# A change to a kernel

A Trainium2 kernel in raw Bass. Each change is traced through the code before it is run; then its result is given, and at the end why.

## The inputs

From the reference program:

~~~python
kernel_name = 'mk_cond_resid_d2_seqx_r8_5d1e61'
~~~

The reference program's inputs, by name, type and shape:

~~~text
x: float32 [32, 32, 512]
itok_Bx16_0_63: int32 [32, 16]
itok_B_207_1644: int32 [32]
itok_B_0_7: int32 [32]
L0_cond_Wq: float32 [4096, 512]
L0_cond_Wk: float32 [1024, 512]
L0_cond_Wv: float32 [1024, 512]
L0_cond_Wo: float32 [512, 4096]
L0_cond_q_norm_w: float32 [128]
L0_cond_k_norm_w: float32 [128]
L0_cond_k_cache: float32 [64, 32, 8, 128]
L0_cond_v_cache: float32 [64, 32, 8, 128]
L1_cond_W: float32 [512, 512]
L1_cond_Wr: float32 [8, 512]
L1_cond_A: float32 [8, 16, 512]
L1_cond_B: float32 [8, 512, 16]
~~~

## The kernel

This version passes the check below. Parts that the changes do not touch are left out, as marked.

~~~python
from contextlib import ExitStack
import concourse.bass as bass
from concourse import mybir
ALU = mybir.AluOpType
ACT = mybir.ActivationFunctionType
AX = mybir.AxisListType
F32 = mybir.dt.float32
F32R = mybir.dt.float32r
I32 = mybir.dt.int32
BF16 = mybir.dt.bfloat16
P = 128
BATCH, SEQ, HID = 32, 32, 512
D, HQ, HK = 128, 32, 8
PAGES, PSIZE, NPP = 64, 32, 16
L = NPP * PSIZE
REP = HQ // HK
GK = 2
GROUPS = HK // GK
TILES = BATCH * SEQ // P
ROWS = P // SEQ
PAIRS = ROWS * GK
KC = HID // P
LC = L // P
PPC = P // PSIZE
KEYS = L + SEQ
SLOTS = 4
HALVES = 10
PARTS = GROUPS * HALVES + 4
NBLK = 3
GQ = GK * REP
TOKENS_CACHED = PAGES * PSIZE
SCALE = 1.0 / float(D) ** 0.5
EPS = 1e-6
BIG = 1e30
# ... lines 35 to 49 left out
def program(nc, xT, x, kv, wqkv, wo, block_table, seqlens, lang, qw, kw, inv_freq, w1T, aT, bT, out, y_dram):
    mask_dram = nc.dram_tensor("mask_rows", (BATCH, KEYS), BF16, kind="Internal").ap()
    ctx = ExitStack()
    with ctx:
        sb = lambda n, s, d=F32: ctx.enter_context(nc.sbuf_tensor(n, s, d))
        pb = lambda n, s: ctx.enter_context(nc.psum_tensor(n, s, F32))
        sem = lambda n: ctx.enter_context(nc.semaphore(n))
        w_hi = sb("w_hi", [P, NBLK, KC, 512], F32R)
        w_lo = sb("w_lo", [P, NBLK, KC, 512], F32R)
# ... lines 59 to 61 left out
        x_raw = sb("x_raw", [P, KC, P])
        x_hi = sb("x_hi", [P, KC, P], F32R)
        x_lo = sb("x_lo", [P, KC, P], F32R)
        raw = sb("raw", [P, 512])
        rope_u = sb("rope_u", [P, 512])
        rope_v = sb("rope_v", [P, 512])
        squares = sb("squares", [P, 512], BF16)
# ... lines 69 to 75 stand in the diff
        qT_hi = sb("qT_hi", [P, GK, ROWS, REP, SEQ], F32R)
        qT_lo = sb("qT_lo", [P, GK, ROWS, REP, SEQ], F32R)
        kv_rows = sb("kv_rows", [P, ROWS, LC, 2 * GK * D])
        kT = sb("kT", [P, SLOTS, 2, KEYS], F32R)
        k_new = sb("k_new", [P, ROWS, GK, 2, SEQ], F32R)
        soft = sb("soft", [P, 2 * KEYS + 2 * (L + P)])
        scores = soft[:, 0:2 * KEYS].rearrange("p (a n) -> p a n", a=2)
        probs = soft[:, 2 * KEYS:].rearrange("p (a n) -> p a n", a=2)
# ... lines 84 to 86 left out
        pT = sb("pT", [P, L + P])
        oT_hi = sb("oT_hi", [P, GQ, P], F32R)
        oT_lo = sb("oT_lo", [P, GQ, P], F32R)
        mask = sb("mask", [P, ROWS, KEYS], BF16)
        y_tile = sb("y_tile", [P, HID])
        ident = sb("ident", [P, P])
        cos = sb("cos", [P, TILES, D // 2])
        sin = sb("sin", [P, TILES, D // 2])
        table = sb("table", [P, 4, D])
        norm_w = sb("norm_w", [P, 2, D])
        warm = sb("warm", [P, 1])
        minus_half = sb("minus_half", [P, REP])
        half_pi = sb("half_pi", [P, 1])
        row_i = sb("row_i", [BATCH, 1], I32)
        row_f = sb("row_f", [BATCH, 1])
# ... lines 102 to 104 left out
        row_base = sb("row_base", [P, BATCH * LC])
        step_idx = sb("step_idx", [P, ROWS * LC], I32)
        expert = sb("expert", [P, E_])
        SX = pb("SX", [P, 1024])
        PT = pb("PT", [P, 1024])
        O = pb("O", [P, 512])
# ... lines 111 to 117 stand in the diff
                 "kT_done kT_hi_ready kT_ready mask_made mask_stored mask0_in mask1_in "
                 "s_done min_ready exp_done rden_ready probs_ready "
                 "pT_done pT_ready pv_done o_hi_ready o_ready y_done "
                 "l1_turned l1_thi l1_tlo l1_h l1_hcopy l1_g l1_e l1_gh l1_ghT l1_ghThi l1_ghTlo "
                 "l1_base l1_sum l1_out trig_w step_idx_ready base_ready warm").split()
        sm = {n: sem(n) for n in names}
        kv_in = [sem(f"kv{b}_in") for b in range(ROWS)]
        l1_y_in = [sem(f"l1_y{b}_in") for b in range(ROWS)]
        freq = y_tile[:, 288:288 + D // 2]
        seq_i = y_tile.bitcast(I32)[:, 352:352 + BATCH]
        lang_i = y_tile.bitcast(I32)[:, 384:384 + BATCH]
# ... lines 129 to 133 left out
        pair_gt = rope_u[:, :].rearrange("p (t e f) -> p t e f", t=TILES, e=E_)
        pair_eq = rope_v[:, :].rearrange("p (t e f) -> p t e f", t=TILES, e=E_)
# ... lines 136 to 150 left out
        wide = [SX[:, 0:512], SX[:, 512:1024], PT[:, 0:512], PT[:, 512:1024], O[:, :], KT[:, :]]
        narrow = [PROJ, MISC]
        y_turned = lambda t: lambda c: (wo_hi[:, t, c * P:(c + 1) * P], wo_lo[:, t, c * P:(c + 1) * P])
        SX_AT = 512 - 9 * SEQ
# ... lines 155 to 161 stand in the diff
        L1_LO_AT = ((6, 2), (6, 3), (6, 6), (6, 7))
        WO_FIRST = 2 * NBLK
        def half_parts(m):
            if m < WO_FIRST:
# ... lines 166 to 185 left out
        key_index = rope_v[:, :]
        BLOCK_AT = (1, 3, 5)
        L1_SUB = 10
        def next_tile(g, t):
            return (g + 1, 0) if isinstance(t, int) and t == TILES - 1 else (g, t + 1)
        def table_parts(t):
            c, s = ((a[:, t, :] if isinstance(t, int) else a[:, bass.ds(t, 1), :].rearrange("p a n -> p (a n)"))
# ... lines 193 to 201 left out
        def _(sp):
# ... lines 203 to 207 left out
            def load_half(g, m):
                src = (wqkv[bass.ds(g * NBLK + m // 2, 1), :, :] if m < WO_FIRST
# ... lines 210 to 217 left out
            def load_l1(m):
                sp.wait_ge(sm["w_lo_ready"], GROUPS * HALVES + m - 1)
                if m < 2:
                    dst, src = stage[:, m, :, :], w1T.rearrange("p (c n) -> p c n", c=KC)[:, 2 * m:2 * m + 2, :]
                else:
                    dst, src = l1_stage(m), aT.rearrange("p (c n) -> p c n", c=KC) if m == 2 else bT[:, :]
                sp.dma_start(dst, src).then_inc(sm["stage1_in" if m % 2 else "stage0_in"], 16)
            def load_x(i, tn):
                sp.wait_ge(sm["x_ready"], i)
                sp.nop(nofuse=True)
                sp.dma_start(x_raw[:, :, :], xT[bass.ds(tn, 1), :, :].rearrange("a p n -> p (a n)")
                             .rearrange("p (c n) -> p c n", c=KC)).then_inc(sm["xT_in"], 16)
            def load_mask(i, t, half):
# ... lines 231 to 233 left out
                sp.dma_start(mask[:, 2 * half:2 * half + 2, :].rearrange("p b n -> p (b n)"),
                             rows.to_broadcast([P, 2 * KEYS])).then_inc(sm["mask1_in" if half else "mask0_in"], 16)
            sp.dma_start(pages_i, block_table.to_broadcast([P, BATCH * NPP])).then_inc(sm["bt_in"], 16)
            sp.dma_start(x_raw[:, :, :], xT[0, :, :].rearrange("p (c n) -> p c n", c=KC)).then_inc(sm["xT_in"], 16)
# ... lines 238 to 240 left out
            sp.wait_ge(sm["mask_made"], 1)
            sp.dma_start(mask_dram[:, :], y_tile.bitcast(BF16)[0:BATCH, 0:KEYS]).then_inc(sm["mask_stored"], 16)
# ... lines 243 to 246 left out
            for half in range(2):
                sp.dma_start(mask[:, 2 * half:2 * half + 2, :].rearrange("p b n -> p (b n)"),
                             mask_dram[2 * half:2 * half + 2, :].rearrange("(a b) n -> a (b n)", a=1)
                             .to_broadcast([P, 2 * KEYS])).then_inc(sm["mask1_in" if half else "mask0_in"], 16)
            sp.wait_ge(sm["x_ready"], 1)
            sp.dma_start(x_raw[:, :, :], xT[1, :, :].rearrange("p (c n) -> p c n", c=KC)).then_inc(sm["xT_in"], 16)
# ... lines 253 to 255 left out
            sp.wait_ge(sm["trig"], 2 + ROWS)
            def body(g, t, final):
                i = g * TILES + t
                fixed = isinstance(t, int)
                last = final and fixed and t == TILES - 1
# ... lines 261 to 268 left out
                sp.dma_start(y_tile[:, :], y_rows[bass.ds(t, 1), :, :].rearrange("a p n -> p (a n)")
# ... lines 270 to 273 left out
                if not last:
# ... lines 275 to 284 left out
                if not last:
# ... lines 286 to 295 left out
                if last:
                    for b in range(ROWS):
                        n = 1 if b == ROWS - 1 else 2
# ... lines 299 to 304 left out
                sp.dma_start(y_rows[bass.ds(t, 1), :, :].rearrange("a p n -> p (a n)"), y_tile[:, :]
# ... lines 306 to 308 left out
            for t in range(TILES):
                sp.wait_ge(sm["l1_sum"], t + 1)
                sp.dma_start(out_rows[t, :, :], y_all[:, t, :]).then_inc(sm["l1_out"], 16)
            sp.wait_ge(sm["l1_out"], 16 * TILES)
# ... lines 313 to 325 stand in the diff
                mm = three_pass(PROJ[:, :], xs, lambda c: (w_hi[:, k, c, :], w_lo[:, k, c, :]), n, first, KC - 1)
                if first + n == KC:
                    mm.then_inc(sm["proj_done"], 1)
            def turn_keys(i, p):
                b, h = p // GK, p % GK
                n = i * PAIRS + p
                if h == 0:
                    pe.wait_ge(kv_in[b], (i + 1) * 16 * LC)
                if not (isinstance(n, int) and n == 0):
                    pe.wait_ge(sm["kT_ready"], n)
# ... lines 336 to 352 stand in the diff
            def score(i, p):
                b, h = p // GK, p % GK
                n = i * PAIRS + p
                if p < GK:
# ... lines 357 to 366 left out
            def turn_probs(i, p):
                b = p // GK
                pe.wait_ge(sm["probs_ready"], i * PAIRS + p + 1)
                for c in range(LC):
                    nc.tensor.transpose(PT[:, c * P:(c + 1) * P], probs[:, p % 2, c * P:(c + 1) * P], ident[:, :])
                nc.tensor.transpose(PT[:, L:L + P], probs[:, p % 2, new_rows(b)], ident[:, :]
                                    ).then_inc(sm["pT_done"], 1)
            def weigh(i, p):
                b, h = p // GK, p % GK
                pe.wait_ge(sm["pT_ready"], i * PAIRS + p + 1)
                pe.wait_ge(sm["o_ready"], CREDIT + i * PAIRS + p)
                if p == 0:
                    pe.wait_ge(sm["v_own_ready"], i + 1)
                cols = slice(h * D, (h + 1) * D)
                for c in range(LC):
                    nc.tensor.matmul(O[:, 0:P], kv_rows[:, b, c, GK * D + h * D:GK * D + (h + 1) * D], pT[:, c * P:(c + 1) * P],
                                     start=c == 0, stop=False)
                nc.tensor.matmul(O[:, 0:P], v_own[:, b, cols], pT[:, L:L + P], start=False, stop=True
                                 ).then_inc(sm["pv_done"], 1)
            def project_out(i, h, part, wcount):
                first, n = part
                if h == 0 and first == 0:
                    pe.wait_ge(sm["y_added"], CREDIT + i)
                pe.wait_ge(sm["w_lo_ready"], wcount + 2 * h)
                pe.wait_ge(sm["o_ready"], CREDIT + i * PAIRS + PAIRS - GK + h + 1)
                mm = three_pass(MISC[:, :], lambda c: (oT_hi[:, c, :], oT_lo[:, c, :]),
                                lambda c: (wo_hi[:, c, :], wo_lo[:, c, :]), n, h * REP + first, GQ - 1)
                if h == GK - 1 and first + n == REP:
                    mm.then_inc(sm["y_done"], 1)
            pe.wait_ge(sm["ident_ready"], 2)
# ... lines 397 to 409 stand in the diff
            turn_q(0, 1)
            score(0, 1)
            def body(g, t, final):
                i = g * TILES + t
                fixed = isinstance(t, int)
                end_of_group = fixed and t == TILES - 1
                last = final and end_of_group
                wcount = g * HALVES + (HALVES if end_of_group else 0)
                fill = [[(0, c) for c in range(KC)], [(1, 0), (1, 1)], [(1, 2), (1, 3)],
                        [(2, 0), (2, 1)], [(2, 2), (2, 3)], [], [], []]
                for p in range(PAIRS):
                    turn_probs(i, p)
                    if p + 3 < PAIRS:
                        turn_keys(i, p + 3)
                    elif not last:
                        turn_keys(i + 1, p + 3 - PAIRS)
                    if p == PAIRS - 1:
                        project_out(i, 0, (0, REP // 2), g * HALVES + WO_FIRST + 2)
                    if p + 2 < PAIRS:
                        score(i, p + 2)
                    elif not last:
# ... lines 431 to 444 stand in the diff
            def turn_y(t):
                for c in range(KC):
                    tr = nc.tensor.transpose(wide[t % 6][:, c * P:(c + 1) * P], y_all[:, t, c * P:(c + 1) * P], ident[:, :])
                tr.then_inc(sm["l1_turned"], 1)
# ... lines 449 to 459 left out
            def turn_gh(t):
# ... lines 461 to 463 left out
                nc.tensor.transpose(narrow[t % 2][:, 0:P], gh[:, t, :], ident[:, :]).then_inc(sm["l1_ghT"], 1)
            def up(t):
                pe.wait_ge(sm["l1_ghTlo"], t + 1)
                ah, al = x_hi[:, t % 4, :], x_lo[:, t % 4, :]
# ... lines 468 to 499 left out
        def _(act):
            act.dma_start(seq_i[:, :], seqlens.to_broadcast([P, BATCH])).then_inc(sm["pos_in"], 16)
            act.dma_start(freq[:, :], inv_freq.to_broadcast([P, D // 2])).then_inc(sm["pos_in"], 16)
            act.dma_start(row_i[:, :], seqlens.rearrange("a b -> b a")).then_inc(sm["row_in"], 16)
            act.dma_start(norm_w[:, 0, :], qw.to_broadcast([P, D])).then_inc(sm["consts_in"], 16)
            act.dma_start(norm_w[:, 1, :], kw.to_broadcast([P, D])).then_inc(sm["consts_in"], 16)
            act.dma_start(lang_i[:, :], lang.to_broadcast([P, BATCH])).then_inc(sm["lang_in"], 16)
            def sines():
                act.wait_ge(sm["trig"], 2)
                nc.scalar.activation(cos[:, :, :], cos[:, :, :], ACT.Sin, bias=half_pi[:, 0:1], scale=-1.0
                                     ).then_inc(sm["const_ready"], 1)
                nc.scalar.activation(sin[:, :, :], sin[:, :, :], ACT.Sin).then_inc(sm["const_ready"], 1)
            def take_block(i, k):
                act.wait_ge(sm["sq_ready"], i * NBLK + k)
                act.wait_ge(sm["proj_done"], i * NBLK + k + 1)
                act.wait_ge(sm["uv_ready"], i * NBLK + k)
                if k == 0:
                    nc.scalar.activation(raw[:, 0:GK * D], PROJ[:, 0:GK * D], ACT.Copy)
                    act.wait_ge(sm["v_own_ready"], i)
                    nc.scalar.activation(v_next[:, :], PROJ[:, GK * D:512], ACT.Copy).then_inc(sm["raw_ready"], 1)
                else:
                    nc.scalar.activation(raw[:, :], PROJ[:, :], ACT.Copy).then_inc(sm["raw_ready"], 1)
            def square_block(i, k):
                act.wait_ge(sm["raw_ready"], i * NBLK + k + 1)
                act.wait_ge(sm["ms_ready"], i * NBLK + k)
                n = GK if k == 0 else REP
                for r in range(n):
                    sq = nc.scalar.activation(squares[:, r * D:(r + 1) * D], raw[:, r * D:(r + 1) * D], ACT.Square,
                                              accum_out=sumsq[:, k, r:r + 1])
                sq.then_inc(sm["sq_ready"], 1)
            def keep_v(i):
                act.wait_ge(sm["raw_ready"], i * NBLK + 1)
                act.wait_ge(sm["pv_done"], CREDIT + i * PAIRS)
                act.nop(nofuse=True)
                for b in range(ROWS):
                    rows = slice(b * SEQ, (b + 1) * SEQ)
                    kept = nc.scalar.activation(v_own[rows, b, :], v_next[rows, :], ACT.Copy)
                kept.then_inc(sm["v_own_ready"], 1)
            def take_kT(i, p):
                act.wait_ge(sm["kT_done"], i * PAIRS + p + 1)
                nc.scalar.activation(kT[:, p % SLOTS, 0, 0:L], KT[:, :], ACT.Copy).then_inc(sm["kT_hi_ready"], 1)
            def take_kT_new(i):
                act.wait_ge(sm["kT_new_done"], i + 1)
                act.wait_ge(sm["slots_ready"], 2 * i)
                nc.scalar.activation(k_new[:, :, :, 0, :].rearrange("p b h s -> p h b s"),
                                     K_NEW.rearrange("p (h b s) -> p h b s", h=GK, b=ROWS), ACT.Copy
                                     ).then_inc(sm["kT_new_hi_ready"], 1)
            def take_qT(i, h):
                act.wait_ge(sm["q_turned"], i * GK + h + 1)
                src = PROJ if h else MISC
                nc.scalar.activation(qT_hi[:, h, :, :, :].rearrange("p b r s -> p r b s"),
                                     src[:, :].rearrange("p (r b s) -> p r b s", r=REP, b=ROWS), ACT.Copy
                                     ).then_inc(sm["qT_hi_ready"], 1)
            def take_pT(i, p):
                act.wait_ge(sm["pT_done"], i * PAIRS + p + 1)
                nc.scalar.activation(pT[:, :], PT[:, 0:L + P], ACT.Copy).then_inc(sm["pT_ready"], 1)
            def exponent(i, p):
                act.wait_ge(sm["min_ready"], CREDIT + i * PAIRS + p + 1)
                nc.scalar.activation(probs[:, p % 2, 0:KEYS], scores[:, p % 2, :], ACT.Exp, bias=min_all[:, p:p + 1],
                                     scale=-1.0, accum_out=den[:, p:p + 1]).then_inc(sm["exp_done"], 1)
            def round_half(n, m, hi, src):
                act.wait_ge(sm["stage1_in" if m % 2 else "stage0_in"], (n // 2 + m // 2 + 1) * 16)
                nc.scalar.activation(hi, src, ACT.Copy).then_inc(sm["w_hi_ready"], 1)
            def round_weights(g, t, p, final):
                for m in range(HALVES):
# ... lines 565 to 570 left out
                    else:
                        act.wait_ge(sm["proj_done"], (g + 1) * TILES * NBLK - NBLK + m // 2 + 1)
                    round_half(group * HALVES, m, half_parts(m)[0], stage[:, m % 2, :, :])
                for m in range(4):
                    if final and (t, p) == L1_HI_AT[m]:
                        act.wait_ge(sm["proj_done"], GROUPS * TILES * NBLK - NBLK + max(m - 1, 0) + 1)
                        round_half(GROUPS * HALVES, m, l1_parts(m)[0], l1_stage(m))
            act.wait_ge(sm["setup"], 1)
            nc.scalar.activation(warm[:, :], half_pi[:, 0:1], ACT.Sin).then_inc(sm["warm"], 1)
            def startup_block(k, in_count, src):
                for half in range(2):
                    c = 2 * half
# ... lines 583 to 588 stand in the diff
            startup_block(1, 0, lambda half: w1_stage[:, 2 * half:2 * half + 2, :])
            act.wait_ge(sm["warm"], 1)
# ... lines 591 to 603 stand in the diff
            take_kT(0, 2)
            act.dma_start(y_dram[:, :], x[:, :]).then_inc(sm["y_init"], 16)
            take_qT(0, 1)
            act.wait_ge(sm["v_zero"], 1)
            keep_v(0)
            exponent(0, 1)
            def body(g, t, final):
# ... lines 611 to 630 stand in the diff
                    if not last and p == PAIRS - 1:
                        keep_v(i + 1)
                    if isinstance(t, int):
                        round_weights(g, t, p, final)
            walk(act, body)
            def take_h(t):
                act.wait_ge(sm["l1_h"], t + 1)
                nc.scalar.activation(h_all[:, t, :], narrow[t % 2][:, 0:ER + E_], ACT.Copy).then_inc(sm["l1_hcopy"], 1)
            for t in range(TILES):
# ... lines 640 to 642 left out
                nc.scalar.activation(wo_hi[:, t, :], wide[t % 6], ACT.Copy).then_inc(sm["l1_thi"], 1)
# ... lines 644 to 649 left out
            for t in range(TILES):
                act.wait_ge(sm["l1_ghT"], t + 1)
                nc.scalar.activation(x_hi[:, t % 4, :], narrow[t % 2][:, 0:P], ACT.Copy).then_inc(sm["l1_ghThi"], 1)
        @block.vector
        def _(dve):
            V = nc.vector
            count = [0]
            def setup(ins):
                count[0] += 1
                ins.then_inc(sm["setup"], 1)
                dve.wait_ge(sm["setup"], count[0])
# ... lines 661 to 674 left out
                        rest_half(GROUPS * HALVES, m, lo, hi, l1_stage(m))
            def startup_rest(k, src):
                for half in range(2):
                    c = 2 * half
# ... lines 679 to 686 stand in the diff
            def rotate(i, k):
                dve.wait_ge(sm["raw_ready"], i * NBLK + k + 1)
                dve.wait_ge(sm["sum_ready"], i * NBLK + k)
                dve.wait_ge(sm["rot_ready"], i * NBLK + k)
                dve.wait_ge(sm["table_ready"], (i + 1) * 8)
                n, tc = (GK, 2) if k == 0 else (REP, 0)
                w = n * D
                V.tensor_tensor(rope_u[:, 0:w].rearrange("p (r d) -> p r d", d=D), raw[:, 0:w].rearrange("p (r d) -> p r d", d=D),
                                table[:, tc:tc + 1, :].to_broadcast([P, n, D]), ALU.mult)
                r4 = lambda a: a[:, 0:w].rearrange("p (r f d) -> p r f d", r=n, f=2)
                V.scalar_tensor_tensor(r4(rope_v)[:, :, 0, :], r4(raw)[:, :, 1, :], -1.0,
                                       table[:, tc + 1:tc + 2, 0:64].to_broadcast([P, n, 64]), ALU.mult, ALU.mult)
                V.tensor_tensor(r4(rope_v)[:, :, 1, :], r4(raw)[:, :, 0, :],
                                table[:, tc + 1:tc + 2, 64:128].to_broadcast([P, n, 64]), ALU.mult
                                ).then_inc(sm["uv_ready"], 1)
            def mean_square(i, k):
                n = GK if k == 0 else REP
                dve.wait_ge(sm["sq_ready"], i * NBLK + k + 1)
                V.tensor_scalar(meansq[:, k, 0:n], sumsq[:, k, 0:n], 1.0 / D, EPS, ALU.mult, ALU.add
                                ).then_inc(sm["ms_ready"], 1)
            def minimum(i, p):
# ... lines 708 to 710 left out
                if not (isinstance(n, int) and n < 2):
# ... lines 712 to 715 left out
                V.tensor_tensor_reduce(scores[:, p % 2, :], SX[:, SX_AT:SX_AT + KEYS], mask[:, b, :], 1.0, BIG,
                                       ALU.add, ALU.min, min_all[:, p:p + 1]).then_inc(sm["min_ready"], 1)
            def normalise(i, p):
# ... lines 719 to 721 left out
                V.tensor_scalar(probs[:, p % 2, 0:KEYS], probs[:, p % 2, 0:KEYS], rden[:, p:p + 1], None, ALU.mult
                                ).then_inc(sm["probs_ready"], 1)
            def take_o(i, p):
                b, h = p // GK, p % GK
                dve.wait_ge(sm["pv_done"], CREDIT + i * PAIRS + p + 1)
                src = O[:, 0:P].rearrange("p (r s) -> p r s", r=REP)
                hi = oT_hi[:, h * REP:(h + 1) * REP, b * SEQ:(b + 1) * SEQ]
                lo = oT_lo[:, h * REP:(h + 1) * REP, b * SEQ:(b + 1) * SEQ]
# ... lines 730 to 732 left out
            def rest_kT(i, p):
                dve.wait_ge(sm["kT_hi_ready"], i * PAIRS + p + 1)
                V.tensor_tensor(kT[:, p % SLOTS, 1, 0:L], KT[:, :], kT[:, p % SLOTS, 0, 0:L].bitcast(F32), ALU.subtract
                                ).then_inc(sm["kT_ready"], 1)
            def rest_kT_new(i):
                dve.wait_ge(sm["kT_new_hi_ready"], i + 1)
                V.tensor_tensor(k_new[:, :, :, 1, :].rearrange("p b h s -> p h b s"),
                                K_NEW.rearrange("p (h b s) -> p h b s", h=GK, b=ROWS),
                                k_new[:, :, :, 0, :].rearrange("p b h s -> p h b s").bitcast(F32), ALU.subtract
                                ).then_inc(sm["kT_new_ready"], 1)
            def fill_slots(i, half):
                dve.wait_ge(sm["kT_new_ready"], i + 1)
                n = i * PAIRS + half * SLOTS
                if not (isinstance(n, int) and n == 0):
                    dve.wait_ge(sm["s_done"], n)
                V.tensor_copy(kT[:, :, :, L:KEYS],
                              k_new[:, 2 * half:2 * half + 2, :, :, :].rearrange("p b h z s -> p (b h) z s")
                              ).then_inc(sm["slots_ready"], 1)
            def rest_qT(i, h):
                dve.wait_ge(sm["qT_hi_ready"], i * GK + h + 1)
                turned = lambda q: q[:, h, :, :, :].rearrange("p b r s -> p r b s")
                src = PROJ if h else MISC
                V.tensor_tensor(turned(qT_lo), src[:, :].rearrange("p (r b s) -> p r b s", r=REP, b=ROWS),
                                turned(qT_hi).bitcast(F32), ALU.subtract).then_inc(sm["qT_ready"], 1)
            def add_y(i, dst):
                dve.wait_ge(sm["y_done"], CREDIT + i + 1)
                dve.wait_ge(sm["y_in"], (i + 1) * 16)
                V.tensor_tensor(dst, y_tile[:, :], MISC[:, :], ALU.add).then_inc(sm["y_added"], 1)
            setup(V.memset(half_pi[:, :], 1.5707963267948966))
            setup(V.memset(minus_half[:, :], -0.5))
            per_row = lambda a, j: a[j * SEQ:(j + 1) * SEQ, :].rearrange("p (t j) -> p t j", j=ROWS)[:, :, j]
            dve.wait_ge(sm["pos_in"], 32)
            dve.wait_ge(sm["iota_ready"], ROWS)
            for j in range(ROWS):
                setup(V.tensor_copy(pos[j * SEQ:(j + 1) * SEQ, :], per_row(seq_i, j)))
            setup(V.tensor_scalar(pos[:, :], pos[:, :], in_page[:, 0:1], None, ALU.add))
            half_d = D // 2
            ang, turns = (a[:, :].rearrange("p (t n) -> p t n", t=TILES) for a in (rope_u, raw))
            setup(V.tensor_tensor(ang, pos[:, :].rearrange("p (t a) -> p t a", a=1).to_broadcast([P, TILES, half_d]),
                                  freq[:, :].rearrange("p (a n) -> p a n", a=1).to_broadcast([P, TILES, half_d]), ALU.mult))
            setup(V.tensor_scalar(turns, ang, 0.15915494309189535, MAGIC, ALU.mult, ALU.add))
            setup(V.tensor_scalar(turns, turns, -MAGIC, None, ALU.add))
            setup(V.scalar_tensor_tensor(sin[:, :, :], turns, -TWO_PI_1, ang, ALU.mult, ALU.add))
            setup(V.scalar_tensor_tensor(sin[:, :, :], turns, -TWO_PI_2, sin[:, :, :], ALU.mult, ALU.add))
            setup(V.scalar_tensor_tensor(sin[:, :, :], turns, -TWO_PI_3, sin[:, :, :], ALU.mult, ALU.add))
            V.tensor_scalar(sin[:, :, :], sin[:, :, :], -PI_LOW, PI_LOW, ALU.max, ALU.min).then_inc(sm["trig"], 1)
            dve.wait_ge(sm["trig"], 1)
# ... lines 780 to 792 stand in the diff
            dve.wait_ge(sm["const_ready"], 2)
            first_table = table_parts(0)
            for dst, a, w in first_table:
                V.tensor_tensor(dst, a, w, ALU.mult).then_inc(sm["table_ready"], 1)
            startup_rest(1, lambda half: w1_stage[:, 2 * half:2 * half + 2, :])
            dve.wait_ge(sm["trig"], 2)
# ... lines 799 to 812 stand in the diff
            rotate(0, 2)
            normalise(0, 0)
            mean_square(0, 2)
            rest_kT(0, 2)
            split_x(1)
            dve.wait_ge(sm["lang_in"], 16)
            for j in range(ROWS):
                V.tensor_copy(lang_t[j * SEQ:(j + 1) * SEQ, :], per_row(lang_i, j)).then_inc(sm["trig"], 1)
            rest_qT(0, 1)
            minimum(0, 1)
            def body(g, t, final):
                i = g * TILES + t
# ... lines 825 to 830 stand in the diff
                        normalise(i + 1, 0)
                    if p + 2 < PAIRS:
                        minimum(i, p + 2)
                    elif not last:
# ... lines 835 to 837 left out
                    if p + 3 < PAIRS:
                        rest_kT(i, p + 3)
                    elif not last:
                        rest_kT(i + 1, p + 3 - PAIRS)
                    if not last:
                        if p in (1, 2, 4):
# ... lines 844 to 855 stand in the diff
                if not (final and fixed and t >= TILES - 2):
                    split_x(i + 2)
                add_y(i, y_all[:, TILES - 1, :] if last else y_tile[:, :])
            walk(dve, body)
# ... lines 860 to 872 left out
            gating(V.tensor_tensor(gate, ex.rearrange("p (a e) -> p a e", a=1).to_broadcast(te),
                                   lang_t[:, :].rearrange("p (t a) -> p t a", a=1).to_broadcast(te), ALU.is_equal))
            gating(V.scalar_tensor_tensor(lg, gate, 5.0, h_all[:, :, ER:ER + E_], ALU.mult, ALU.add))
            gating(V.tensor_tensor(lower, ex.rearrange("p (a f) -> p a f", a=1).to_broadcast([P, E_, E_]),
                                   ex.rearrange("p (e a) -> p e a", a=1).to_broadcast([P, E_, E_]), ALU.is_lt))
            other = lg.rearrange("p t (a f) -> p t a f", a=1).to_broadcast(tee)
            own = lg.rearrange("p t (e a) -> p t e a", a=1).to_broadcast(tee)
            gating(V.tensor_tensor(pair_gt, other, own, ALU.is_gt))
            gating(V.tensor_tensor(pair_eq, other, own, ALU.is_equal))
            gating(V.tensor_tensor(pair_eq, pair_eq, lower.rearrange("p (a e) f -> p a e f", a=1).to_broadcast(tee), ALU.mult))
            gating(V.tensor_tensor(pair_gt, pair_gt, pair_eq, ALU.add))
            gating(V.tensor_reduce(rank, pair_gt, AX.X, ALU.add))
            gating(V.tensor_reduce(top, lg, AX.X, ALU.max))
            gating(V.tensor_tensor(lg, lg, top.rearrange("p (t a) -> p t a", a=1).to_broadcast(te), ALU.subtract))
            assert gs[0] == L1_SUB
            dve.wait_ge(sm["l1_e"], 1)
            gating(V.scalar_tensor_tensor(gate, rank, 1.5, expo, ALU.is_lt, ALU.mult))
            gating(V.tensor_reduce(total, gate, AX.X, ALU.add))
            gating(V.reciprocal(total, total))
            gating(V.tensor_scalar(total, total, 2.0, None, ALU.mult))
            gating(V.tensor_tensor(gate, gate, total.rearrange("p (t a) -> p t a", a=1).to_broadcast(te), ALU.mult))
            for t in range(TILES):
                V.tensor_tensor(gh[:, t, :].rearrange("p (e r) -> p e r", e=E_),
                                h_all[:, t, 0:ER].rearrange("p (e r) -> p e r", e=E_),
                                gate[:, t, :].rearrange("p (e a) -> p e a", a=1).to_broadcast([P, E_, R_]), ALU.mult
                                ).then_inc(sm["l1_gh"], 1)
            def rest_ghT(t):
                dve.wait_ge(sm["l1_ghThi"], t + 1)
                V.tensor_tensor(x_lo[:, t % 4, :], narrow[t % 2][:, 0:P], x_hi[:, t % 4, :].bitcast(F32), ALU.subtract
# ... lines 902 to 904 left out
            for t in range(TILES):
                dve.wait_ge(sm["l1_base"], t + 1)
                V.tensor_tensor(y_all[:, t, :], wide[t % 6], y_all[:, t, :], ALU.add).then_inc(sm["l1_sum"], 1)
# ... lines 908 to 910 left out
        def _(pool):
            G = nc.gpsimd
            G.memset(ident[:, :], 0.0).then_inc(sm["ident_ready"], 1)
            pool.wait_ge(sm["ident_ready"], 1)
            G.affine_select(out=ident[:, :], in_=ident[:, :], compare_op=ALU.not_equal, fill=1.0, base=0,
                            pattern=[[-1, P]], channel_multiplier=1).then_inc(sm["ident_ready"], 1)
            for j in range(ROWS):
                if j > 0:
                    pool.wait_ge(sm["iota_ready"], j)
                G.iota(in_page[j * SEQ:(j + 1) * SEQ, :], [[0, 1]], base=0, channel_multiplier=1,
                       allow_small_or_imprecise_dtypes=True).then_inc(sm["iota_ready"], 1)
            pool.wait_ge(sm["iota_ready"], ROWS)
            G.iota(key_index, [[1, L]], base=0, channel_multiplier=0, allow_small_or_imprecise_dtypes=True
                   ).then_inc(sm["iota_ready"], 1)
            pool.wait_ge(sm["iota_ready"], ROWS + 1)
            G.iota(expert[:, :], [[1, E_]], base=0, channel_multiplier=0, allow_small_or_imprecise_dtypes=True
                   ).then_inc(sm["iota_ready"], 1)
            def gather(b, first, n):
                for c in range(first, first + n):
                    G.indirect_dma_start(kv_rows[:, b, c, :], None, kv[:, :],
                                         bass.IndirectOffsetOnAxis(ap=step_idx[:, b * LC + c:b * LC + c + 1], axis=0)
                                         ).then_inc(kv_in[b], 16)
            def take_indices(t, nth):
                pool.nop(nofuse=True)
                G.tensor_copy(step_idx[:, :], row_base[:, bass.ds(t * (ROWS * LC), ROWS * LC)]
                              ).then_inc(sm["step_idx_ready"], 1)
                pool.wait_ge(sm["step_idx_ready"], nth)
                pool.nop(nofuse=True)
            def make_table(i, tn):
# ... lines 940 to 945 stand in the diff
                pool.wait_ge(sm["uv_ready"], nth)
# ... lines 947 to 962 stand in the diff
            pool.wait_ge(sm["bt_in"], 16)
            G.tensor_copy(pages_f, pages_i).then_inc(sm["idx_ready"], 1)
            pool.wait_ge(sm["idx_ready"], 1)
            for j in range(PPC):
                q = slice(j * PSIZE, (j + 1) * PSIZE)
                G.tensor_scalar(row_base[q, :], pages_f[q, :].rearrange("p (a j) -> p a j", j=PPC)[:, :, j],
                                float(PSIZE), in_page[q, 0:1], ALU.mult, ALU.add).then_inc(sm["idx_ready"], 1)
# ... lines 970 to 978 stand in the diff
            pool.wait_ge(sm["const_ready"], 2)
            make_table(1, 1)
            def body(g, t, final):
                i = g * TILES + t
                fixed = isinstance(t, int)
                last = final and fixed and t == TILES - 1
# ... lines 985 to 989 left out
                b = ROWS - 1
# ... lines 991 to 993 left out
                if last:
                    return
                rotate_sum(i + 1, 0)
                if fixed and t == TILES - 1:
                    G.tensor_scalar(row_base[:, :], row_base[:, :], float(TOKENS_CACHED), 0.0, ALU.add, ALU.add
                                    ).then_inc(sm["base_ready"], 1)
                    pool.wait_ge(sm["base_ready"], g + 1)
                for row in range(ROWS):
# ... lines 1002 to 1004 left out
                rotate_sum(i + 1, 1)
                next_values(1)
                rotate_sum(i + 1, 2)
# ... lines 1008 to 1011 left out
def kernel(x, itok_Bx16_0_63, itok_B_207_1644, itok_B_0_7, L0_cond_Wq, L0_cond_Wk, L0_cond_Wv, L0_cond_Wo,
# ... lines 1013 to 1018 left out
    x2 = np.asarray(x).reshape(BATCH * SEQ, HID)
    xT = x2.reshape(TILES, P, KC, P).transpose(0, 3, 2, 1).reshape(TILES, P, KC * P)
    k4 = np.asarray(L0_cond_k_cache).reshape(TOKENS_CACHED, GROUPS, GK * D)
    v4 = np.asarray(L0_cond_v_cache).reshape(TOKENS_CACHED, GROUPS, GK * D)
    kv = np.concatenate([k4, v4], axis=2).transpose(1, 0, 2).reshape(GROUPS * TOKENS_CACHED, 2 * GK * D)
    wq, wk, wv, wo = (np.asarray(a) for a in (L0_cond_Wq, L0_cond_Wk, L0_cond_Wv, L0_cond_Wo))
    blocks = []
    for g in range(GROUPS):
        n = GK * D
        blocks.append(chunked(np.concatenate([wk[g * n:(g + 1) * n], wv[g * n:(g + 1) * n]], axis=0).T))
        for h in range(GK):
            r = (g * GK + h) * REP * D
            blocks.append(chunked(wq[r:r + REP * D].T))
    wo_l = wo.T.reshape(GROUPS * 2, REP, D, HID).transpose(0, 2, 1, 3).reshape(GROUPS * 2, D, REP * HID)
# ... lines 1033 to 1053 left out
~~~

## The check

Each version is built for the chip and then run in the instruction-level simulator with its race detector on. The run must end, and the outputs must be finite and agree with the reference within bounds. A version can fail by a data race, a semaphore race, a deadlock, NaN or inf, wrong values, a read of memory that it has not written, or a refusal by the build. The simulator fills memory that was never written with NaN and refuses most reads of bytes that still belong to an earlier tile. The race detector takes semaphore waits and drains, with what follows from them, as order. Queue order serves between TensorE's matmuls and transposes, except in the row-tile case below; on another engine it does not order a compute instruction's write after an earlier compute instruction's read, whatever the distance. It also counts as data races, when nothing orders them, two engines on one PSUM bank and 32-partition quadrant, reads included; two matmuls from different row tiles of one tiling mode into one bank and quadrant; and two Pool instructions in which different Q7 cores both read or both write the same 16 partitions, the cores being counted from each operand's start partition. A wait on an engine's compute instruction covers its earlier compute instructions. Most reads of SBUF or PSUM bytes last written under another tensor's name are refused, padding included.

## Change 1, to the kernel above

~~~diff
--- before.py
+++ after.py
@@ -69,7 +69,7 @@
         sumsq = sb("sumsq", [P, NBLK, REP])
         meansq = sb("meansq", [P, NBLK, REP])
         rstd = sb("rstd", [P, REP])
-        q_rot = sb("q_rot", [P, 512])
+        q_rot = sb("q_rot", [P, GK, 512])
         k_rot = sb("k_rot", [P, GK * D])
         v_next = sb("v_next", [P, GK * D])
         v_own = sb("v_own", [P, ROWS, GK * D])
@@ -111,7 +111,7 @@
         KT = pb("KT", [P, 512])
         PROJ = pb("PROJ", [P, 512])
         MISC = pb("MISC", [P, 512])
-        names = ("pos_in row_in consts_in lang_in bt_in ident_ready iota_ready setup trig const_ready idx_ready v_zero "
+        names = ("pos_in row_in row_ready consts_in lang_in bt_in ident_ready iota_ready setup trig const_ready idx_ready v_zero "
                  "stage0_in stage1_in w1_in w_hi_ready w_lo_ready xT_in x_hi_ready x_ready y_init y_in y_added y_stored "
                  "proj_done raw_ready sq_ready ms_ready pow_ready uv_ready sum_ready rot_ready table_ready "
                  "kT_new_done kT_new_hi_ready kT_new_ready slots_ready q_turned qT_hi_ready qT_ready v_own_ready "
@@ -155,7 +155,7 @@
         score_parts = ((0, 9 * SEQ), (9 * SEQ, KEYS))
         def new_rows(b):
             return slice(L - b * SEQ, L - b * SEQ + P)
-        K_NEW = PROJ[:, 0:GK * P]
+        K_NEW = MISC[:, 0:GK * P]
         HI_AT = ((6, 1), (6, 2), (6, 4), (6, 6), (7, 0), (7, 2), (0, 0), (0, 1), (0, 4), (0, 5))
         LO_AT = ((6, 2), (6, 3), (6, 5), (6, 7), (7, 1), (7, 3), (0, 1), (0, 2), (0, 5), (0, 6))
         L1_HI_AT = ((6, 1), (6, 2), (6, 5), (6, 6))
@@ -313,13 +313,11 @@
         @block.tensor
         def _(pe):
             xs = lambda c: (x_hi[:, c, :], x_lo[:, c, :])
-            def proj(i, k, part, wcount, new_keys_first=False):
+            def proj(i, k, part, wcount):
                 first, n = part
                 if first == 0:
                     if k == 0:
                         pe.wait_ge(sm["x_ready"], i + 1)
-                    if k == NBLK - 1 and new_keys_first:
-                        pe.wait_ge(sm["kT_new_ready"], i + 1)
                     pe.wait_ge(sm["raw_ready"], i * NBLK + k)
                 if first % 2 == 0:
                     pe.wait_ge(sm["w_lo_ready"], wcount + 2 * k + (first + n - 1) // 2 + 1)
@@ -336,17 +334,20 @@
                 for c in range(LC):
                     tr = nc.tensor.transpose(KT[:, c * P:(c + 1) * P], kv_rows[:, b, c, h * D:(h + 1) * D], ident[:, :])
                 tr.then_inc(sm["kT_done"], 1)
-            def turn_k(i, blocks):
+            def turn_k(i):
                 pe.wait_ge(sm["rot_ready"], i * NBLK + 1)
-                pe.wait_ge(sm["raw_ready"], i * NBLK + blocks)
                 for h in range(GK):
                     tr = nc.tensor.transpose(K_NEW[:, h * P:(h + 1) * P], k_rot[:, h * D:(h + 1) * D], ident[:, :])
                 tr.then_inc(sm["kT_new_done"], 1)
             def turn_q(i, h):
                 pe.wait_ge(sm["rot_ready"], i * NBLK + 2 + h)
+                if h == 0:
+                    pe.wait_ge(sm["kT_new_ready"], i + 1)
+                else:
+                    pe.wait_ge(sm["raw_ready"], i * NBLK + NBLK)
                 dst = PROJ if h else MISC
                 for r in range(REP):
-                    tr = nc.tensor.transpose(dst[:, r * P:(r + 1) * P], q_rot[:, r * D:(r + 1) * D], ident[:, :])
+                    tr = nc.tensor.transpose(dst[:, r * P:(r + 1) * P], q_rot[:, h, r * D:(r + 1) * D], ident[:, :])
                 tr.then_inc(sm["q_turned"], 1)
             def q_of(b, h):
                 return tuple(q[:, h, b, :, :].rearrange("p r s -> p (r s)") for q in (qT_hi, qT_lo))
@@ -397,13 +398,13 @@
             halves = ((0, KC // 2), (KC // 2, KC // 2))
             for half in halves:
                 proj(0, 0, half, 0)
-            turn_keys(0, 0)
             for half in halves:
                 proj(0, 1, half, 0)
-            turn_k(0, 2)
+            turn_keys(0, 0)
+            turn_k(0)
+            proj(0, 2, halves[0], 0)
+            turn_q(0, 0)
             turn_keys(0, 1)
-            turn_q(0, 0)
-            proj(0, 2, halves[0], 0, True)
             score(0, 0)
             proj(0, 2, halves[1], 0)
             turn_keys(0, 2)
@@ -431,14 +432,14 @@
                         score(i + 1, p + 2 - PAIRS)
                     for k, c in fill[p] if not last else []:
                         proj(i + 1, k, (c, 1), wcount)
-                    if not last and p == 4:
+                    if not last and p == 3:
                         pe.wait_ge(sm["y_added"], CREDIT + i)
+                        turn_k(i + 1)
+                    if not last and p == 5:
                         turn_q(i + 1, 0)
-                    if not last and p == 5:
-                        turn_k(i + 1, NBLK)
+                    weigh(i, p)
                     if not last and p == 6:
                         turn_q(i + 1, 1)
-                    weigh(i, p)
                 project_out(i, 0, (REP // 2, REP // 2), g * HALVES + WO_FIRST + 2)
                 project_out(i, 1, (0, REP), g * HALVES + WO_FIRST + 2)
             walk(pe, body)
@@ -583,6 +584,8 @@
                     if in_count:
                         act.wait_ge(sm["stage1_in" if half else "stage0_in"], in_count)
                     nc.scalar.activation(w_hi[:, k, c:c + 2, :], src(half), ACT.Copy).then_inc(sm["w_hi_ready"], 1)
+            act.wait_ge(sm["xT_in"], 16)
+            nc.scalar.activation(x_hi[:, :, :], x_raw[:, :, :], ACT.Copy).then_inc(sm["x_hi_ready"], 1)
             startup_block(0, 32, lambda half: stage[:, half, :, :])
             sines()
             act.wait_ge(sm["w1_in"], 16)
@@ -591,13 +594,13 @@
             nc.scalar.activation(warm[:, :], half_pi[:, 0:1], ACT.Exp).then_inc(sm["warm"], 1)
             take_block(0, 0)
             square_block(0, 0)
-            take_kT(0, 0)
             take_block(0, 1)
             square_block(0, 1)
+            take_kT(0, 0)
             take_kT_new(0)
-            take_kT(0, 1)
             startup_block(2, 48, lambda half: stage[:, half, :, :])
             take_qT(0, 0)
+            take_kT(0, 1)
             exponent(0, 0)
             take_block(0, 2)
             square_block(0, 2)
@@ -611,20 +614,21 @@
                 i = g * TILES + t
                 last = final and isinstance(t, int) and t == TILES - 1
                 for p in range(PAIRS):
+                    if not last and p == PAIRS - 1:
+                        take_qT(i + 1, 1)
                     take_pT(i, p)
                     if p + 3 < PAIRS:
                         take_kT(i, p + 3)
                     elif not last:
                         take_kT(i + 1, p + 3 - PAIRS)
+                    if not last and p == 3:
+                        take_kT_new(i + 1)
                     if not last and p == 5:
                         take_qT(i + 1, 0)
-                        take_kT_new(i + 1)
                     if p + 2 < PAIRS:
                         exponent(i, p + 2)
                     elif not last:
                         exponent(i + 1, p + 2 - PAIRS)
-                    if not last and p == 6:
-                        take_qT(i + 1, 1)
                     if not last and p in (0, 2, 4):
                         take_block(i + 1, p // 2)
                         square_block(i + 1, p // 2)
@@ -679,8 +683,9 @@
                     rest_half(2 * k, half, w_lo[:, k, c:c + 2, :], w_hi[:, k, c:c + 2, :], src(half))
             def split_x(i):
                 dve.wait_ge(sm["xT_in"], (i + 1) * 16)
-                dve.wait_ge(sm["proj_done"], i * NBLK)
-                V.tensor_copy(x_hi[:, :, :], x_raw[:, :, :]).then_inc(sm["x_hi_ready"], 1)
+                if not (isinstance(i, int) and i == 0):
+                    dve.wait_ge(sm["proj_done"], i * NBLK)
+                    V.tensor_copy(x_hi[:, :, :], x_raw[:, :, :]).then_inc(sm["x_hi_ready"], 1)
                 dve.wait_ge(sm["x_hi_ready"], i + 1)
                 V.tensor_tensor(x_lo[:, :, :], x_raw[:, :, :], x_hi[:, :, :].bitcast(F32), ALU.subtract
                                 ).then_inc(sm["x_ready"], 1)
@@ -780,13 +785,6 @@
             V.scalar_tensor_tensor(cos[:, :, :], sin[:, :, :], -1.0, sin[:, :, :], ALU.mult, ALU.max
                                    ).then_inc(sm["trig"], 1)
             split_x(0)
-            dve.wait_ge(sm["row_in"], 16)
-            dve.wait_ge(sm["iota_ready"], 2 + ROWS)
-            setup(V.tensor_copy(row_f[:, :], row_i[:, :]))
-            mask_row = y_tile.bitcast(BF16)[0:BATCH, 0:KEYS]
-            setup(V.memset(mask_row[:, L:KEYS], 0.0))
-            V.tensor_scalar(mask_row[:, 0:L], key_index[0:BATCH, :], row_f[:, 0:1], BIG, ALU.is_ge, ALU.mult
-                            ).then_inc(sm["mask_made"], 1)
             startup_rest(0, lambda half: stage[:, half, :, :])
             dve.wait_ge(sm["consts_in"], 32)
             setup(V.tensor_scalar(norm_w[:, 0, :], norm_w[:, 0, :], -SCALE, None, ALU.mult))
@@ -799,14 +797,21 @@
             dve.wait_ge(sm["mask_made"], 1)
             rotate(0, 0)
             mean_square(0, 0)
-            rest_kT(0, 0)
             rotate(0, 1)
             mean_square(0, 1)
+            V.tensor_tensor(rope_u[:, :], rope_u[:, :], rope_v[:, :], ALU.add).then_inc(sm["sum_ready"], 1)
+            dve.wait_ge(sm["sum_ready"], 2)
+            dve.wait_ge(sm["pow_ready"], 2)
+            dve.wait_ge(sm["rot_ready"], 1)
+            V.tensor_tensor(q_rot[:, 0, :].rearrange("p (r d) -> p r d", d=D), rope_u[:, :].rearrange("p (r d) -> p r d", d=D),
+                            rstd[:, :].rearrange("p (r a) -> p r a", a=1).to_broadcast([P, REP, D]), ALU.mult
+                            ).then_inc(sm["rot_ready"], 1)
+            rest_kT(0, 0)
             rest_kT_new(0)
             fill_slots(0, 0)
-            rest_kT(0, 1)
             startup_rest(2, lambda half: stage[:, half, :, :])
             rest_qT(0, 0)
+            rest_kT(0, 1)
             dve.wait_ge(sm["w_lo_ready"], 4)
             V.memset(probs[:, :, KEYS:L + P], 0.0)
             minimum(0, 0)
@@ -825,6 +830,8 @@
                 fixed = isinstance(t, int)
                 last = final and fixed and t == TILES - 1
                 for p in range(PAIRS):
+                    if not last and p == PAIRS - 1:
+                        rest_qT(i + 1, 1)
                     if p + 1 < PAIRS:
                         normalise(i, p + 1)
                     elif not last:
@@ -844,12 +851,11 @@
                             rotate(i + 1, p // 2)
                         if p in (1, 3, 5):
                             mean_square(i + 1, p // 2)
+                        if p == 3:
+                            rest_kT_new(i + 1)
                         if p == 5:
                             rest_qT(i + 1, 0)
-                            rest_kT_new(i + 1)
                             fill_slots(i + 1, 0)
-                        if p == 6:
-                            rest_qT(i + 1, 1)
                     take_o(i, p)
                     if fixed:
                         rest_weights(g, t, p, final)
@@ -940,6 +946,10 @@
                 pool.wait_ge(sm["uv_ready"], i * NBLK)
                 for dst, a, w in table_parts(tn):
                     G.tensor_tensor(dst, a, w, ALU.mult).then_inc(sm["table_ready"], 1)
+            def make_rstd(i, k):
+                n = GK if k == 0 else REP
+                pool.wait_ge(sm["ms_ready"], i * NBLK + k + 1)
+                G.tensor_tensor(rstd[:, 0:n], meansq[:, k, 0:n], minus_half[:, 0:n], ALU.pow).then_inc(sm["pow_ready"], 1)
             def rotate_sum(i, k):
                 n = GK if k == 0 else REP
                 nth = i * NBLK + k + 1
@@ -947,16 +957,16 @@
                 pool.nop(nofuse=True)
                 w = n * D
                 G.tensor_tensor(rope_u[:, 0:w], rope_u[:, 0:w], rope_v[:, 0:w], ALU.add).then_inc(sm["sum_ready"], 1)
-                pool.wait_ge(sm["ms_ready"], nth)
-                G.tensor_tensor(rstd[:, 0:n], meansq[:, k, 0:n], minus_half[:, 0:n], ALU.pow).then_inc(sm["pow_ready"], 1)
+                make_rstd(i, k)
                 pool.wait_ge(sm["sum_ready"], nth)
                 pool.wait_ge(sm["pow_ready"], nth)
                 if k == 0:
                     pool.wait_ge(sm["kT_new_done"], i)
                     dst = k_rot[:, :]
                 else:
-                    pool.wait_ge(sm["q_turned"], i * GK + k - 1)
-                    dst = q_rot[:, :]
+                    if not (isinstance(i, int) and i == 0):
+                        pool.wait_ge(sm["q_turned"], i * GK + k - 2)
+                    dst = q_rot[:, k - 1, :]
                 G.tensor_tensor(dst.rearrange("p (r d) -> p r d", d=D), rope_u[:, 0:w].rearrange("p (r d) -> p r d", d=D),
                                 rstd[:, 0:n].rearrange("p (r a) -> p r a", a=1).to_broadcast([P, n, D]), ALU.mult
                                 ).then_inc(sm["rot_ready"], 1)
@@ -970,9 +980,18 @@
             pool.wait_ge(sm["idx_ready"], 1 + PPC)
             take_indices(0, 1)
             gather(0, 0, LC)
+            pool.wait_ge(sm["row_in"], 16)
+            pool.wait_ge(sm["iota_ready"], 2 + ROWS)
+            G.tensor_copy(row_f[:, :], row_i[:, :]).then_inc(sm["row_ready"], 1)
+            pool.wait_ge(sm["row_ready"], 1)
+            mask_row = y_tile.bitcast(BF16)[0:BATCH, 0:KEYS]
+            G.memset(mask_row[:, L:KEYS], 0.0).then_inc(sm["row_ready"], 1)
+            pool.wait_ge(sm["row_ready"], 2)
+            G.tensor_scalar(mask_row[:, 0:L], key_index[0:BATCH, :], row_f[:, 0:1], BIG, ALU.is_ge, ALU.mult
+                            ).then_inc(sm["mask_made"], 1)
             G.memset(v_own[:, :, :], 0.0).then_inc(sm["v_zero"], 1)
             rotate_sum(0, 0)
-            rotate_sum(0, 1)
+            make_rstd(0, 1)
             gather(1, 0, LC)
             rotate_sum(0, 2)
             gather(2, 0, LC)
~~~

### Trace

1. Hunks in order.
 - q_rot grows to [P, GK, 512], 2 KiB more per partition.
 - `row_ready` is a new semaphore.
 - K_NEW moves from PROJ to MISC columns 0:256.
 - proj loses its `kT_new_ready` wait.
 - turn_k loses its `raw_ready` wait. turn_q gains `kT_new_ready` (h=0) or `raw_ready` 3i+3 (h=1) and reads `q_rot[:, h]`.
 - The startup and steady PE orders change: turn_k at p=3, turn_q 0 at p=5, turn_q 1 after weigh at p=6.
 - ACT writes the first x_hi. The ACT order changes: take_kT_new at p=3, take_qT 1 at the head of p=7.
 - DVE split_x(0) drops its copy. The mask build leaves DVE, and the second block's sum and multiply at startup come to DVE. Steady rests move likewise.
 - Pool gains make_rstd, the mask build and new q_turned counts.

2. MISC ownership in a steady tile. MISC holds y (project_out, read by add_y), K_NEW and q head 0. PE at p=3 runs `pe.wait_ge(sm["y_added"], CREDIT + i)` and then turn_k(i+1). Is tile i-1's add_y done by then? The wait names it, the same wait that formerly guarded turn_q. turn_q(i+1,0) at p=5 waits `kT_new_ready` i+2, the increment of rest_kT_new(i+1), which reads K_NEW after waiting for ACT's `kT_new_hi_ready`. Both readers are thus done before MISC is overwritten. project_out(i,0) at p=7 writes MISC after q head 0 is read by ACT and DVE. Its printed waits are y_added CREDIT+i, w_lo_ready, and o_ready for CREDIT+8i+7 or more. The first call is h=0, first=0, so it needs o_ready of p=6 in tile i (8-2+0+1=7). take_o(i,6) follows rest_qT(i+1,0) at DVE p=5, and a wait on an engine's compute instruction covers its earlier compute instructions. rest_qT itself waited for take_qT. MISC is ordered.

3. PROJ in a steady tile. turn_q(i+1,1) writes PROJ after `raw_ready` 3(i+1)+3, block 2's copy by ACT. ACT takes block 2 at p=4, needing proj_done 3(i+1)+3. fill puts (2,2),(2,3) at p=4, so PE issues it at p=4, before p=5. proj(i+2,0) at p=0 of the next tile waits only raw_ready; do the PROJ reads of take_qT(i+1,1) and rest_qT(i+1,1) come before it? They now sit at p=7, before take_pT(i,7) and normalise(i+1,0). Next-tile PE p=0 runs turn_probs(i+1,0) first, with probs_ready (i+1)*8+1, the increment of normalise(i+1,0) on DVE, issued after rest_qT(i+1,1). Covered, as rest_qT follows take_qT.

4. score(i+1,1) at PE p=7 needs head 1 of qT. rest_qT(i+1,1) is at DVE p=7 start, before minimum(i+1,1). PE turn_q 1 comes after weigh(i,6), before p=7's turn_probs(i,7). No cycle: ACT's take_qT at p=7 needs q_turned, which needs weigh(i,6), which needs pT_ready of p=6 (ACT p=6) and o_ready of take_o(i,5) (DVE p=5). DVE p=5 includes rest_qT(i+1,0), needing take_qT at ACT p=5 and turn_q 0 at PE p=5 before weigh(i,5). Then fill_slots(i+1,0) waits s_done 8(i+1)+0, meaning score(i,7), issued by PE at p=5 before turn_q. These close.

5. turn_k at PE p=3 waits rot_ready 3(i+1)+1, Pool's rotate_sum(i+1,0). That needs uv_ready from rotate(i+1,0) and mean_square at DVE p=1, and ACT's block 0 at p=0. Rotates run on an unseen condition, probably p in (1,2,4) with p//2 giving 0,1,2. DVE p=3 rest_kT_new waits ACT p=3 take_kT_new, which waits PE's turn_k before weigh(i,3). ACT's take_kT_new also waits `slots_ready` 2(i+1): both fill_slots of tile i, the second presumably early in the tile; its line is not printed. If it sat at p=4 or later there would be a cycle. fill_slots(i,1) waits s_done 8i+4, i.e. score(i,3), issued at PE p=1; kT slots for half 1 are first read by score(i,4) at PE p=2. So it has to run before p=2's score, hence before p=3. This follows from score's need of the new keys, though the wait line is left out.

6. turn_q(i+1,0) at p=5 waits rot_ready 3(i+1)+2, Pool's rotate_sum(i+1,1), fed by DVE rotate at p=2 and mean_square at p=3, ahead of the DVE blocks at p=5. turn_q 1 at p=6 needs rotate(i+1,2) at p=4, mean_square at p=5, and Pool. Pool rotate_sum(i+1,2) for k=2 waits q_turned 2(i+1)+0: tile i's turns, done. That guards q_rot slot 1, last read by turn_q(i,1), the (2i+2)th. For k=1 it waits 2(i+1)-1=2i+1: turn_q(i,0), the slot-0 reader. For i=0 no wait is needed as nothing precedes. For i=1 k=1: 1, correct.

7. Startup PE: proj 0 both halves, proj 1, turn_keys 0, turn_k(0), proj(0,2) first half, turn_q(0,0), turn_keys 1, score(0,0). turn_k needs rot_ready 1; the Pool path is make_table-free rotate_sum(0,0), needing DVE's rotate(0,0) and mean_square(0,0). proj(0,2) waits raw_ready 2 and w_lo_ready 5: rest_half of block 2 by DVE `startup_rest(2)`, which follows rest_kT(0,0) and rest_kT_new(0), before rest_qT. PE turn_keys(0,0) precedes proj(0,2). ACT: take_kT(0,0), take_kT_new(0), startup_block(2). No cycle. turn_q(0,0) needs rot_ready 2, DVE's own multiply, which precedes.
 turn_keys(0,1) waits kT_ready 1. ACT take_qT(0,0) then take_kT(0,1), DVE rest_qT then rest_kT(0,1), matching PE.

8. DVE's startup sum at block 1. rope_u for block 0: DVE `rotate(0,1)` waits sum_ready 1 and rot_ready 1, so Pool is done reading rope_u. The sum follows rotate's rope_u and rope_v writes on the same engine with no wait. Does DVE queue order serve a same-engine read after write? The Trainium skill says a DRAIN does not make a same-engine read-after-write safe, and names a semaphore, one intervening DVE op, or strict ordering as cures. Between the writes and the sum, mean_square(0,1) intervenes: it waits sq_ready only, which does not follow uv_ready. The last rope_v write, with uv_ready, precedes mean_square, and no `uv_ready` wait stands before the sum.

9. Does anything passing show that DVE order alone is refused? Setup ops wait on their own semaphore each time; `dve.wait_ge(sm["trig"], 1)` and the split `x_hi_ready` wait likewise follow every dependent op. Rest_kT_new to fill_slots waits `kT_new_ready`. The stated race rule takes semaphore waits and drains as order, and queue order only between TensorE's matmuls and transposes, except in the row-tile case; "on another engine it does not order a compute instruction's write after an earlier compute instruction's read, whatever the distance". Could mean_square's intervening op serve as order? It issues ms_ready, which DVE never waits on before the sum. The Vector page says the next op does not start until the pipe empties, a start gap and not a visibility fence, with one intervening op curing the stale read on silicon. Could another wait cover it? sq_ready 2 comes from ACT's square_block(0,1), which waits raw_ready 2 and ms_ready 1: ms_ready 1 is mean_square(0,0), before rotate(0,1). No cover.

10. So the writes of rope_u and rope_v lie before the sum with one intervening op. Later `dve.wait_ge(sm["pow_ready"], 2)` covers mean_square(0,1) and earlier instructions, since make_rstd(0,1) waits ms_ready 2, but it comes after the sum, not before. The sum both reads and rewrites rope_u unordered.

11. Other places.
 - Pool: rotate_sum(0,2) waits nth=3 for uv, sum and pow; sum_ready 3 needs DVE's increment 2, which came first because DVE rotate(0,2) waits sum_ready 2 and rot_ready 2.
 - rstd: make_rstd(0,1) overwrites rstd[:,0:4] after Pool's own multiply of block 0 reads it. Pool reaches it directly with only `ms_ready` 2. mean_square(0,1) follows rotate(0,1), which waits rot_ready 1, so it is ordered. make_rstd(0,2) waits ms_ready 3, after DVE's multiply.
 - Mask: y_tile freq and lang_i regions lie at columns 288 to 416, while 544 bf16 use columns 0:272; no overlap. row_f, key_index and iota are waited for. key_index is rope_v: rotate(0,0) follows `mask_made`.
 - x_hi: ACT waits xT_in 16; DVE waits x_hi_ready 1.

12. The remaining places close. What decides is the DVE sum after rotate(0,1): its inputs were written by the same engine with a mean_square between and no wait on uv_ready 2, in a kernel whose dependent DVE pairs wait everywhere else printed. It is met at startup on every schedule, and off TensorE the detector is stated to count only waits and drains, with what follows from them. The forecast is a data race on rope_u and rope_v, with the chance left that in-order DVE read-after-write past an intervening op is accepted.

Verdict before the run: it fails with a data race (chance of passing: 33 in 100).

### Result

The version failed with a data race.

~~~text
RaceCondition: Single-core race (core 0)
READ(rope_u) without proper synchronization with prior op WRITE(rope_u) which is DVE instruction #34, but this READ is only synchronized with DVE instructions through #33.
Prior Instruction I-4812 : DVE TensorTensor wait:S[table_ready]>=8 out=[dt.float32@rope_u_set:[[512, 128], [1, 512]]] in=[dt.float32@raw_set:[[512, 128], [1, 512]], dt.float32@table_set:[[512, 128], [0, 4], [1, 128]]] op=AluOpType.mult 
Current Instruction I-4817 : DVE TensorTensor out=[dt.float32@rope_u_set:[[512, 128], [1, 512]]] in=[dt.float32@rope_u_set:[[512, 128], [1, 512]], dt.float32@rope_v_set:[[512, 128], [1, 512]]] op=AluOpType.add  update:S[sum_ready]++1
~~~

## Trying a fix

Steps 8 to 10 found this. I-4812 (DVE #34) is the rope_u product of rotate(0,1); I-4817 is the startup sum, ordered only through #33. The sum needs a wait on `uv_ready` 2, whose increment ends rotate(0,1) and also covers rope_v.

~~~diff
--- before.py
+++ after.py
@@ -800,4 +800,5 @@
             rotate(0, 1)
             mean_square(0, 1)
+            dve.wait_ge(sm["uv_ready"], 2)
             V.tensor_tensor(rope_u[:, :], rope_u[:, :], rope_v[:, :], ALU.add).then_inc(sm["sum_ready"], 1)
             dve.wait_ge(sm["sum_ready"], 2)
~~~

rotate(0,0) and rotate(0,1) each raise `uv_ready` once, so 2 is reached by instructions already issued and no cycle arises; rotate(0,2) comes later. The wait orders all three writes before the sum. The multiply already waits for `sum_ready` 2, `pow_ready` 2 and `rot_ready` 1. What remains is a second fault hidden later, likely in the steady order or in the left-out position of the second fill_slots. Chance of passing: 83 in 100.

The patched version passed the check.

The run confirms that the sum is now ordered after all three rotate writes and that the rest of the changed version passes. The patch cures the fault: the wait names the producing writes and adds no further order. It gives up no part of the change. The remaining risk named before the run, in the steady order or the left-out position of the second `fill_slots`, did not show as a fault. The patched version was not run on a chip.

## Why change 1 failed

By the check's statement, semaphore waits and drains, with what follows from them, are order, and queue order serves between TensorE's matmuls and transposes, except in the row-tile case. The message shows that three vector operations in between did not order this vector read of rope_u after its write. Before the change Pool made this sum, after `pool.wait_ge(sm["uv_ready"], nth)`.

On a chip the harm is unclear: the Trainium skill's VectorE page measured stale reads between consecutive operations, but also that one intervening operation removes them.

The trace in hindsight. The forecast was right. Steps 8 and 9 decided it. Step 3 is false in "waits only raw_ready": at its first chunk `proj(i+2,0)` also waits on `x_ready` and `w_lo_ready`, and that `x_ready` count comes from `split_x(i + 2)`, which the vector engine runs after `rest_qT(i + 1, 1)`, so the step's conclusion stands. Step 5 is false in "on an unseen condition": `if p in (1, 2, 4):` is printed, with `rotate(i + 1, p // 2)`. Step 10 is false in "with one intervening op" as to rope_u: two rope_v writes and `mean_square(0, 1)` make three; one holds only for the last rope_v write. Step 5's second `fill_slots` rested on a left-out line and an inference. The result settles step 9's doubt: an intervening operation does not count as order for the detector. The patched version's pass shows that the later places raised no further failure in the simulator.

To carry over. When an operation moves from another engine onto the engine that produced its inputs, check that the wait it had there (here on `uv_ready`) moves with it, or that another wait or a drain gives the same order. Queue order on the vector engine did not replace it for this check.
